# Ordering of q and k scratch loads against deferred follow-up steps in the per-slot program order

A Trainium2 kernel in raw Bass, reviewed for correctness before it was run.

## The reference

~~~python
import numpy as np
import jax
import jax.numpy as jnp
def _softmax(x, axis=-1):
    return jax.nn.softmax(x, axis=axis)
def _gelu(x):
    return jax.nn.gelu(x, approximate=True)
def _silu(x):
    return jax.nn.silu(x)
def _sigmoid(x):
    return jax.nn.sigmoid(x)
def _layernorm(x, axis=-1, eps=1e-05):
    m = jnp.mean(x, axis=axis, keepdims=True)
    v = jnp.var(x, axis=axis, keepdims=True)
    return (x - m) / jnp.sqrt(v + eps)
def _scatter_add(tgt, idx, src, axis=0):
    return tgt.at[idx].add(src)
def _segment_sum(src, seg, n):
    return jax.ops.segment_sum(src, seg, n)
kernel_name = 'mk_prb_d2_jaxref_r8_69645a'
def setup_inputs(seed: int=0):
    np.random.seed(seed)
    _w = jnp.asarray
    def _L0_attn_setup():
        import jax, jax.numpy as jnp
        import numpy as np
        EMBED = 512
        NUM_Q_HEADS = 32
        NUM_KV_HEADS = 8
        HEAD_DIM = EMBED // NUM_Q_HEADS
        N_REP = 4
        key = jax.random.key(seed)
        k_x, k_q, k_k, k_v, k_o = jax.random.split(key, 5)
        B, T = (2, 256)
        kv_dim = HEAD_DIM * NUM_KV_HEADS
        s = 1.0 / np.sqrt(EMBED)
        return {'x': jax.random.normal(k_x, (B, T, EMBED), dtype=jnp.float32), 'Wq': jax.random.normal(k_q, (EMBED, EMBED), dtype=jnp.float32) * s, 'Wk': jax.random.normal(k_k, (kv_dim, EMBED), dtype=jnp.float32) * s, 'Wv': jax.random.normal(k_v, (kv_dim, EMBED), dtype=jnp.float32) * s, 'Wo': jax.random.normal(k_o, (EMBED, EMBED), dtype=jnp.float32) * s}
    _L0_attn_in = _L0_attn_setup()
    def _L0_ffn_setup():
        import jax, jax.numpy as jnp
        import numpy as np
        HIDDEN_SIZE = 512
        D_FF = 4 * HIDDEN_SIZE
        BATCH, SEQ = (2, 256)
        key = jax.random.key(seed)
        k0, k1, k2, k3, k4 = jax.random.split(key, 5)
        scale = 0.02
        return {'hidden_states': jax.random.normal(k0, (BATCH, SEQ, HIDDEN_SIZE), dtype=jnp.float32), 'W1': jax.random.normal(k1, (HIDDEN_SIZE, D_FF), dtype=jnp.float32) * scale, 'fc1_bias': jax.random.normal(k2, (D_FF,), dtype=jnp.float32) * scale, 'W2': jax.random.normal(k3, (D_FF, HIDDEN_SIZE), dtype=jnp.float32) * scale, 'fc2_bias': jax.random.normal(k4, (HIDDEN_SIZE,), dtype=jnp.float32) * scale}
    _L0_ffn_in = _L0_ffn_setup()
    def _L1_attn_setup():
        import jax, jax.numpy as jnp
        import numpy as np
        HIDDEN = 512
        N_HEADS = 32
        N_KV = 8
        HEAD_DIM = HIDDEN // N_HEADS
        Q_PER_KV = N_HEADS // N_KV
        SEQ = 256
        ROPE_BASE = 1000000.0
        POS_SCALE = 1.0
        SM_SCALE = 1.0 / HEAD_DIM
        BLOCK = 64
        LOCAL_BLOCKS = 16
        VERT_STRIDE = 8
        def _blocksparse_mask(seq_len):
            nb = seq_len // BLOCK
            qb = np.arange(nb)[:, None]
            kb = np.arange(nb)[None, :]
            bmask = (kb <= qb) & ((qb - kb < LOCAL_BLOCKS) | ((kb + 1) % VERT_STRIDE == 0))
            emask = np.kron(bmask, np.ones((BLOCK, BLOCK), dtype=bool))
            i = np.arange(seq_len)
            emask &= i[:, None] >= i[None, :]
            return jnp.asarray(emask)
        def _rope(x, cos, sin):
            x1, x2 = jnp.split(x, 2, axis=-1)
            rot = jnp.concatenate([-x2, x1], axis=-1)
            return x * cos[None, :, None, :] + rot * sin[None, :, None, :]
        key = jax.random.key(seed)
        k1, k2, k3, k4, k5 = jax.random.split(key, 5)
        qkv_out = (N_HEADS + 2 * N_KV) * HEAD_DIM
        return {'hidden_states': jax.random.normal(k1, (1, SEQ, HIDDEN), dtype=jnp.float32), 'w_qkv': jax.random.normal(k2, (qkv_out, HIDDEN), dtype=jnp.float32) * 0.02, 'b_qkv': jnp.zeros((qkv_out,), dtype=jnp.float32), 'w_dense': jax.random.normal(k3, (HIDDEN, HIDDEN), dtype=jnp.float32) * 0.02, 'b_dense': jnp.zeros((HIDDEN,), dtype=jnp.float32)}
    _L1_attn_in = _L1_attn_setup()
    def _L1_ffn_setup():
        import jax, jax.numpy as jnp
        import numpy as np
        M = 512
        K = 512
        def _make_2to4_mask(key, shape):
            scores = jax.random.normal(key, shape)
            g = scores.reshape(shape[0], shape[1] // 4, 4)
            rank = jnp.argsort(jnp.argsort(-jnp.abs(g), axis=-1), axis=-1)
            return (rank < 2).reshape(shape).astype(jnp.float32)
        key = jax.random.key(seed)
        k_x, k_w12, k_b12, k_w3, k_b3, k_m = jax.random.split(key, 6)
        x = jax.random.normal(k_x, (4, 256, K), dtype=jnp.float32)
        w12_dense = jax.random.normal(k_w12, (2 * M, K), dtype=jnp.float32) * (1.0 / np.sqrt(K))
        mask12 = _make_2to4_mask(k_m, (2 * M, K))
        w12 = w12_dense * mask12
        b12 = jax.random.normal(k_b12, (2 * M,), dtype=jnp.float32) * 0.01
        w3 = jax.random.normal(k_w3, (M, M), dtype=jnp.float32) * (1.0 / np.sqrt(M))
        b3 = jax.random.normal(k_b3, (M,), dtype=jnp.float32) * 0.01
        return {'x': x, 'w12': w12, 'b12': b12, 'w3': w3, 'b3': b3}
    _L1_ffn_in = _L1_ffn_setup()
    _d = {'L0_attn_x': _L0_attn_in['x'], 'L0_attn_Wq': _L0_attn_in['Wq'], 'L0_attn_Wk': _L0_attn_in['Wk'], 'L0_attn_Wv': _L0_attn_in['Wv'], 'L0_attn_Wo': _L0_attn_in['Wo'], 'L0_ffn_W1': _L0_ffn_in['W1'], 'L0_ffn_fc1_bias': _L0_ffn_in['fc1_bias'], 'L0_ffn_W2': _L0_ffn_in['W2'], 'L0_ffn_fc2_bias': _L0_ffn_in['fc2_bias'], 'L1_attn_w_qkv': _L1_attn_in['w_qkv'], 'L1_attn_b_qkv': _L1_attn_in['b_qkv'], 'L1_attn_w_dense': _L1_attn_in['w_dense'], 'L1_attn_b_dense': _L1_attn_in['b_dense'], 'L1_ffn_w12': _L1_ffn_in['w12'], 'L1_ffn_b12': _L1_ffn_in['b12'], 'L1_ffn_w3': _L1_ffn_in['w3'], 'L1_ffn_b3': _L1_ffn_in['b3']}
    _x0 = _d['L0_attn_x']
    _d['L0_attn_x'] = jax.random.normal(jax.random.fold_in(jax.random.key(seed), 1), (4, 256, 512), dtype=_x0.dtype)
    del _x0
    return _d
def reference(L0_attn_x, L0_attn_Wq, L0_attn_Wk, L0_attn_Wv, L0_attn_Wo, L0_ffn_W1, L0_ffn_fc1_bias, L0_ffn_W2, L0_ffn_fc2_bias, L1_attn_w_qkv, L1_attn_b_qkv, L1_attn_w_dense, L1_attn_b_dense, L1_ffn_w12, L1_ffn_b12, L1_ffn_w3, L1_ffn_b3):
    def _L0_attn_ref(x, Wq, Wk, Wv, Wo):
        import jax, jax.numpy as jnp
        import numpy as np
        EMBED = 512
        NUM_Q_HEADS = 32
        NUM_KV_HEADS = 8
        HEAD_DIM = EMBED // NUM_Q_HEADS
        N_REP = 4
        B, T, C = x.shape
        q = (x @ Wq.T).reshape(B, T, NUM_Q_HEADS, HEAD_DIM).transpose(0, 2, 1, 3)
        k = (x @ Wk.T).reshape(B, T, NUM_KV_HEADS, HEAD_DIM).transpose(0, 2, 1, 3)
        v = (x @ Wv.T).reshape(B, T, NUM_KV_HEADS, HEAD_DIM).transpose(0, 2, 1, 3)
        k = jnp.repeat(k, N_REP, axis=1)
        v = jnp.repeat(v, N_REP, axis=1)
        scale = 1.0 / np.sqrt(HEAD_DIM).astype(np.float32)
        attn = jnp.einsum('bhqd,bhkd->bhqk', q, k) * scale
        attn = jax.nn.softmax(attn, axis=-1)
        out = jnp.einsum('bhqk,bhkd->bhqd', attn, v)
        out = out.transpose(0, 2, 1, 3).reshape(B, T, C)
        return out @ Wo.T
    def _L0_ffn_ref(hidden_states, W1, fc1_bias, W2, fc2_bias):
        import jax, jax.numpy as jnp
        import numpy as np
        HIDDEN_SIZE = 512
        D_FF = 4 * HIDDEN_SIZE
        BATCH, SEQ = (2, 256)
        orig_shape = hidden_states.shape
        x = hidden_states.astype(jnp.float32).reshape(-1, HIDDEN_SIZE)
        h = jax.nn.gelu(x @ W1 + fc1_bias)
        out = (h @ W2).reshape(orig_shape).astype(hidden_states.dtype)
        return out + fc2_bias
    def _L1_attn_ref(hidden_states, w_qkv, b_qkv, w_dense, b_dense):
        import jax, jax.numpy as jnp
        import numpy as np
        HIDDEN = 512
        N_HEADS = 32
        N_KV = 8
        HEAD_DIM = HIDDEN // N_HEADS
        Q_PER_KV = N_HEADS // N_KV
        SEQ = 256
        ROPE_BASE = 1000000.0
        POS_SCALE = 1.0
        SM_SCALE = 1.0 / HEAD_DIM
        BLOCK = 64
        LOCAL_BLOCKS = 16
        VERT_STRIDE = 8
        def _blocksparse_mask(seq_len):
            nb = seq_len // BLOCK
            qb = np.arange(nb)[:, None]
            kb = np.arange(nb)[None, :]
            bmask = (kb <= qb) & ((qb - kb < LOCAL_BLOCKS) | ((kb + 1) % VERT_STRIDE == 0))
            emask = np.kron(bmask, np.ones((BLOCK, BLOCK), dtype=bool))
            i = np.arange(seq_len)
            emask &= i[:, None] >= i[None, :]
            return jnp.asarray(emask)
        def _rope(x, cos, sin):
            x1, x2 = jnp.split(x, 2, axis=-1)
            rot = jnp.concatenate([-x2, x1], axis=-1)
            return x * cos[None, :, None, :] + rot * sin[None, :, None, :]
        B, S, _ = hidden_states.shape
        qkv = jnp.einsum('bsh,oh->bso', hidden_states, w_qkv) + b_qkv
        qkv = qkv.reshape(B, S, N_KV, Q_PER_KV + 2, HEAD_DIM)
        q = qkv[:, :, :, :Q_PER_KV].reshape(B, S, N_HEADS, HEAD_DIM)
        k = qkv[:, :, :, Q_PER_KV]
        v = qkv[:, :, :, Q_PER_KV + 1]
        inv_freq = 1.0 / ROPE_BASE ** (jnp.arange(0, HEAD_DIM, 2, dtype=jnp.float32) / HEAD_DIM)
        t = jnp.arange(S, dtype=jnp.float32) * POS_SCALE
        freqs = jnp.outer(t, inv_freq)
        emb = jnp.concatenate([freqs, freqs], axis=-1)
        cos, sin = (jnp.cos(emb), jnp.sin(emb))
        q = _rope(q, cos, sin)
        k = _rope(k, cos, sin)
        k = jnp.repeat(k, Q_PER_KV, axis=2)
        v = jnp.repeat(v, Q_PER_KV, axis=2)
        mask = _blocksparse_mask(S)
        scores = jnp.einsum('bqhd,bkhd->bhqk', q, k) * SM_SCALE
        scores = jnp.where(mask[None, None], scores, jnp.finfo(scores.dtype).min)
        probs = jax.nn.softmax(scores, axis=-1)
        ctx = jnp.einsum('bhqk,bkhd->bqhd', probs, v).reshape(B, S, HIDDEN)
        out = jnp.einsum('bsh,oh->bso', ctx, w_dense) + b_dense
        return out
    def _L1_ffn_ref(x, w12, b12, w3, b3):
        import jax, jax.numpy as jnp
        import numpy as np
        M = 512
        K = 512
        def _make_2to4_mask(key, shape):
            scores = jax.random.normal(key, shape)
            g = scores.reshape(shape[0], shape[1] // 4, 4)
            rank = jnp.argsort(jnp.argsort(-jnp.abs(g), axis=-1), axis=-1)
            return (rank < 2).reshape(shape).astype(jnp.float32)
        x12 = jnp.einsum('bsk,mk->bsm', x, w12) + b12
        x1, x2 = jnp.split(x12, 2, axis=-1)
        x4 = jax.nn.silu(x1) * x2
        return jnp.einsum('bsm,nm->bsn', x4, w3) + b3
    x = L0_attn_x
    xn = _layernorm(x, axis=-1)
    x = x + _L0_attn_ref(xn, L0_attn_Wq, L0_attn_Wk, L0_attn_Wv, L0_attn_Wo) + _L0_ffn_ref(xn, L0_ffn_W1, L0_ffn_fc1_bias, L0_ffn_W2, L0_ffn_fc2_bias)
    xn = _layernorm(x, axis=-1)
    x = x + _L1_attn_ref(xn, L1_attn_w_qkv, L1_attn_b_qkv, L1_attn_w_dense, L1_attn_b_dense) + _L1_ffn_ref(xn, L1_ffn_w12, L1_ffn_b12, L1_ffn_w3, L1_ffn_b3)
    return x
_drawn_inputs = setup_inputs
def setup_inputs(seed=0):
    import zlib
    import numpy as np
    out = dict(_drawn_inputs(seed))
    spreads = {'L1_attn_b_qkv': (0.0, 0.1), 'L1_attn_b_dense': (0.0, 0.1)}
    factors = {'L0_ffn_fc1_bias': 5.357, 'L0_ffn_fc2_bias': 2.883, 'L1_ffn_b12': 8.0, 'L1_ffn_b3': 6.458}
    for name, (base, spread) in spreads.items():
        noise = np.random.default_rng([zlib.crc32(name.encode()), seed]).standard_normal(out[name].shape)
        drawn = base * np.exp(spread * noise) if base else spread * noise
        out[name] = jnp.asarray(drawn.astype(out[name].dtype))
    for name, factor in factors.items():
        out[name] = (out[name] * factor).astype(out[name].dtype)
    return out
~~~

## The kernel before

This version passed the check below.

Parts that the change does not touch are left out, as marked.

~~~python
from contextlib import ExitStack
import numpy as np
import concourse.bass as bass
from concourse import mybir
F32 = mybir.dt.float32
F32R = mybir.dt.float32r
BF16 = mybir.dt.bfloat16
I32 = mybir.dt.int32
ALU = mybir.AluOpType
ACT = mybir.ActivationFunctionType
AX = mybir.AxisListType
P = 128
B, T, D = 4, 256, 512
HD = 16
NH, NKV = 32, 8
REP = NH // NKV
KT = D // P
QKV = (NH + 2 * NKV) * HD
S = 4
UH = NH // S
TT = T // P
NT = B * TT
LU = B * S
UNITS = 2 * LU
ROWS = 96
MROW = 96
EPS = 1e-5
SCALES = (1.0 / 4.0, 1.0 / 16.0)
MASKED = -1e38
GUESS = 0x5F3759DF
CHUNKS = (2048 // P, 512 // P)
PIECE = 512
RAW = 4
MT_SLOT = 5
RING = 3
ST_BANKS = (0, 1)
WORK_BANKS = (2, 3, 4, 5, 7)
PV_BANK = 6
HID = 4
HT = 4
COST = {"up": 681, "down": 681, "wo": 693, "qkv": 363, "xn": 440, "v": 220, "st": 233, "m": 235, "mt": 110, "pv": 995}
def halves(x):
    return {"up": 4, "down": 2, "wo": 4, "qkv": 8}.get(x[0], 1)
def parts(x):
    return [("part", x, p) for p in range(halves(x) - 1)] + [x]
def slot_of(n):
    return n % RING
def half_tiles(L, h):
    ns = sorted((B * L + 2 * h, B * L + 2 * h + 1), key=slot_of)
    return [TT * (n % B) + t for n in ns for t in range(TT)]
def cost(x):
    return COST.get((x[1] if x[0] == "part" else x)[0], 0)
def spread(slots, fill, weights):
    total = sum(map(cost, fill)) + sum(cost(x) for slot in slots for x in slot)
    done, k, upto = 0.0, 0, 0.0
    for slot, w in zip(slots, weights):
        upto += total * w / sum(weights)
        done += sum(map(cost, slot))
        while k < len(fill) and (cost(fill[k]) == 0 or done + cost(fill[k]) / 2 <= upto):
            slot.append(fill[k])
            done += cost(fill[k])
            k += 1
    slots[-1] += fill[k:]
    return slots
def followers(x):
    if x[0] == "xn":
        return [(1, ("drain", x))]
    if x[0] == "qkv" and direct(x):
        return [(1, ("drain", x)), (1, ("store",) + x[1:])]
    if x[0] == "qkv":
        return [(1, ("drain", x)), (2, ("turn", x)), (4, ("round", x)), (4, ("store",) + x[1:])]
    if x[0] == "up" and x[1] == 0 and x[2] % 2 == 1:
        c = x[2]
        if c == 1:
            return [(0, ("hidden", 0, 0)), (0, ("hidden", 0, 1)), (10, ("hidden_lo", 0, 0)), (11, ("hidden_lo", 0, 1))]
        return [(0, ("hidden", 0, c - 1)), (0, ("hidden", 0, c)), (1, ("hidden_lo", 0, c - 1)), (2, ("hidden_lo", 0, c))]
    if x[0] == "up" and x[1] == 1:
        c = x[2]
        if x[3] == 0:
            return [(0, ("gate", c))]
        return [(0, ("hidden", 1, c)), (2, ("hidden_hi", 1, c)), (3, ("hidden_lo", 1, c))]
    if x[0] == "down":
        return [(1, ("add",) + x[1:])]
    if x[0] == "split":
        return [(1, ("low", x))]
    return []
def with_followers(slots):
    due = [[] for _ in range(len(slots) + 5)]
    o = []
    for g, slot in enumerate(slots):
        head = [k for k, x in enumerate(slot) if x[0] in ("st", "m", "mt", "mrow")]
        cut = head[-1] + 1 if head else 0
        for x in slot[:cut] + due[g] + slot[cut:]:
            o.append(x)
            for d, y in followers(x):
                if d == 0:
                    o.append(y)
                else:
                    due[g + d].append(y)
    for left in due[len(slots):]:
        o += left
    return o
def split(L, what, *ks):
    return [("split", L, what, k) for k in ks]
def start_slots():
    o = [[("stats", 0, 0), ("root", 0, 0), ("rstd", 0, 0), ("ln", 0)] + split(0, "attn", 4, 5)]
    o += [[("xn", 0, 0), ("xn", 0, 1)] + split(0, "attn", 0, 1)]
    o += [[("stats", 0, 1), ("root", 0, 1), ("rstd", 0, 1), ("ln", 1)]]
    o += [parts(("qkv", 0, 2)) + split(0, "attn", 2, 3)]
    o += [parts(("qkv", 0, 0))]
    o += [[("xn", 1, 0), ("xn", 1, 1)] + split(0, "up", 0, 1)]
    o += [parts(("qkv", 0, 1)) + [("v", 0)]]
    o += [parts(("up", 0, 0, 0)) + [("load_q", 2), ("fill", 0)], parts(("up", 0, 1, 0))]
    ms = spread([[("m", 0, i)] for i in range(8)], parts(("qkv", 1, 2)), [1] * 8)
    later = parts(("qkv", 1, 0))
    ms += spread([[("m", 1, i)] for i in range(4)], later, [1] * 4)
    ms[1].append(("fill", 1))
    ms[4].append(("fill", 2))
    ms[7].append(("mrow", 0))
    ms[8] += [("mt", 0), ("load_bias",)]
    ms[9] += split(0, "up", 2, 3)
    ms[10] += split(0, "down", 0, 1)
    return o + ms
def unit_slots(u):
    L, v = divmod(u, LU)
    n, s = divmod(u, S)
    b = n - B * L
    slots = [[("st", u, i)] for i in range(8)]
    for i in range(8):
        if i < 4 and u + 1 < UNITS:
            slots[i].append(("m", u + 1, i + 4))
        if i >= 4 and u + 2 < UNITS:
            slots[i].append(("m", u + 2, i - 4))
        if i == MT_SLOT and u + 1 < UNITS:
            slots[i] += [("mt", u + 1), ("mrow", u + 1)]
    if s == 2 and n + 1 < 2 * B:
        slots[0].append(("load_k", n + 1, 0))
    if s == 0 and n > 0:
        slots[0].append(("load_k", n, 1))
    if 0 < u < UNITS - 2:
        slots[0].append(("load_q", u + 2))
    if u > 0:
        slots[1].append(("pv", u - 1, 1))
        slots[2].append(("norm", u - 1, 0))
        slots[3] += [("norm", u - 1, 1), ("norm", u - 1, 2)]
        slots[4].append(("norm", u - 1, 3))
        slots[5].append(("ctx", u - 1))
    slots[5].append(("pv", u, 0))
    if s == 0 and n > 0:
        slots[2].append(("v", n))
    fill = []
    if u < LU - 1:
        p = u + 1
        fill += parts(("up", 0, 2 * p, 0)) + parts(("up", 0, 2 * p + 1, 0))
    else:
        c, j = divmod(u - (LU - 1), 2)
        if c < 2 * CHUNKS[1]:
            fill += parts(("up", 1, c, j))
    if u == 0:
        slots[5].append(("bias",))
        slots[2].append(("stats", 0, 2, 0))
        slots[3].append(("stats", 0, 2, 1))
        for j in range(3):
            slots[4 + j].append(("newton", 0, 2, j))
    if u == 1:
        slots[2].append(("stats", 0, 3, 0))
        slots[3].append(("stats", 0, 3, 1))
        for j in range(3):
            slots[4 + j].append(("newton", 0, 3, j))
    if s == 0 and B <= n + 2 < 2 * B:
        c = n + 2 - B
        slots[2].append(("stats", 1, c, 0))
        slots[4].append(("stats", 1, c, 1))
        for j in range(3):
            slots[5 + j].append(("newton", 1, c, j))
    if s == 3 and n + 2 < 2 * B:
        for c in ((0, 1, 2) if n == 0 else (n + 2,)):
            slots[2 if n else 2 * c].append(("plus", c // B, TT * (c % B)))
            slots[4 if n else 2 * c + 1].append(("plus", c // B, TT * (c % B) + 1))
    if s == 2 and n + 2 < 2 * B:
        slots[2].append(("ln", n + 2))
        slots[4].append(("xn", n + 2, 0))
        slots[5].append(("xn", n + 2, 1))
    if u < LU:
        fill += [x for t in range(HT) for x in parts(("down", 0, u, t))]
    else:
        q, t = divmod(v - 3, 4)
        if 0 <= q < CHUNKS[1] - 1:
            fill += parts(("down", 1, q, t))
        if u == UNITS - 1:
            for t, i in enumerate((2, 3, 5, 6)):
                slots[i] += parts(("down", 1, q, t))
    if s == 3 and n + 2 < 2 * B:
        k = 4 if u == LU - 1 else len(fill)
        fill[k:k] = parts(("qkv", n + 2, 2))
    if s == 0 and 0 < n < 2 * B - 1:
        fill += parts(("qkv", n + 1, 0))
    if s == 2 and n + 1 < 2 * B:
        fill += parts(("qkv", n + 1, 1))
    if s == 1 and n > 0:
        k = 8 if u < LU else 0
        fill = fill[:k] + parts(("wo", n - 1, 0)) + parts(("wo", n - 1, 1)) + fill[k:]
    if u < LU - 2:
        slots[4] += split(0, "up", 2 * u + 4, 2 * u + 5)
    if 0 < u < LU:
        slots[1] += split(0, "down", 2 * u, 2 * u + 1)
    if u < S:
        slots[7] += split(0, "attn", 6 + u)
    if LU - 6 <= u < LU - 3:
        k = (2, 0, 1)[u - (LU - 6)]
        slots[7] += split(1, "attn", 2 * k, 2 * k + 1)
    if u in (LU + 1, LU + 2):
        k = 6 + 2 * (u - LU - 1)
        slots[3] += split(1, "attn", k)
        slots[7] += split(1, "attn", k + 1)
    if u == LU - 2:
        slots[5] += split(1, "up", 0, 1)
    if u >= LU and v < CHUNKS[1] * 4 - 2:
        slots[5] += split(1, "up", v + 2)
    if u >= LU and v % 4 == 2:
        slots[6] += split(1, "down", 2 * (v // 4), 2 * (v // 4) + 1)
    return spread(slots, fill, WEIGHTS[L])
WEIGHTS = ((1, 1, 1, 1.3, 1.3, 1, 1, 1), (1, 1, 1, 1.3, 1.3, 1, 1, 1))
def end_slots():
    u, n = UNITS - 1, 2 * B - 1
    a, b = parts(("wo", n, 0)), parts(("wo", n, 1))
    return [[("pv", u, 1), ("norm", u, 0), ("norm", u, 1), ("norm", u, 2), ("norm", u, 3), ("ctx", u)] + a[:3] + b[:3], a[3:] + b[3:]]
def program_order():
    slots = start_slots()
    for u in range(UNITS):
        slots += unit_slots(u)
    o = with_followers(slots + end_slots())
    for tile in range(NT):
        k = max(k for k, x in enumerate(o) if adds_to(x) == (1, tile))
        rows = [j for j, x in enumerate(o) if j > k and x[0] == "mrow"]
        o.insert((rows[0] if rows else k) + 1, ("out", tile))
    return o
def adds_to(x):
    if x[0] == "wo":
        return x[1] // B, TT * (x[1] % B) + x[2]
    if x[0] == "plus":
        return x[1], x[2]
    if x[0] == "add":
        L, p, t = x[1:]
        return L, half_tiles(L, 2 * p // CHUNKS[L])[t]
    return None
def work_banks(order, wk):
    bank, before, user = {}, {}, {}
    taken, recent = set(), list(WORK_BANKS)
    for step in order:
        x = step[1] if step[0] == "part" else step
        if (x in wk or x[0] == "up") and x not in bank:
            k = [k for k in recent if k not in taken][0]
            recent.remove(k)
            recent.append(k)
            bank[x], before[x] = k, user.get(k)
            user[k] = x
            taken.add(k)
        y = emptied_by(step)
        if y:
            taken.remove(bank[y])
            recent.remove(bank[y])
            recent.append(bank[y])
    return bank, before
def direct(x):
    return x[0] == "qkv" and x[1] < B
def emptied_by(step):
    if step[0] in ("m", "mt", "v", "wo") or step[0] == "qkv" and not direct(step):
        return step
    if step[0] == "drain" and (step[1][0] == "xn" or direct(step[1])):
        return step[1]
    if step[0] == "add":
        return ("down",) + step[1:]
    if step[0] == "gate":
        return "up", 1, step[1], 0
    if step[0] == "hidden":
        return ("up",) + step[1:] + (step[1],)
    return None
def low_on_dve(x):
    return x[1] == 1 or x[2] != "up" or x[3] >= 24
def numbered(order, *kinds):
    return {x: k for k, x in enumerate(x for x in order if x[0] in kinds)}
def build(nc, x_in, attn_w, up_w, down_w, up_b, qkv_b, out_b, rope, out):
    order = program_order()
    wk = numbered(order, "m", "mt", "xn", "qkv", "v", "wo", "down")
    em = {x: k for k, x in enumerate(y for y in map(emptied_by, order) if y and y[0] != "up" and (y[0] != "qkv" or direct(y)))}
    cp = numbered(order, "xn", "qkv")
    sp = numbered(order, "split")
    pls = numbered(order, "plus")
    lows = [x[1] for x in order if x[0] == "low"]
    lo_dve = {x: k for k, x in enumerate(x for x in lows if low_on_dve(x))}
    lo_pool = {x: k for k, x in enumerate(x for x in lows if not low_on_dve(x))}
    stg = numbered(order, "store")
    stt = {("stats",) + x[1:]: k for x, k in numbered(order, "root").items()}
    ups = numbered(order, "up")
    hids = numbered(order, "hidden")
    hips = {x: k for k, x in enumerate(x for x in order if x[0] == "qkv" and x[1] >= B)}
    rounds = {x: k for k, x in enumerate(x[1] for x in order if x[0] == "round")}
    bank_of, before = work_banks(order, wk)
    add_before, latest = {}, {}
# ... lines 301 to 312 left out
    qscr = nc.dram_tensor("q_parts", (2 * B, S, 2 * HD, UH * T), F32, kind="Internal").ap()
    kscr = nc.dram_tensor("k_parts", (2 * B, 4, HD, NKV * T), F32, kind="Internal").ap()
    with ExitStack() as ctx:
        def sb(name, shape, dt=F32):
            return ctx.enter_context(nc.sbuf_tensor(name, shape, dt))
        def sem(name):
            return ctx.enter_context(nc.semaphore(name))
        banks = ctx.enter_context(nc.psum_tensor("banks", [P, 8, 512], F32))
# ... lines 321 to 447 left out
        def piece(L, what, k):
# ... lines 449 to 454 left out
            if what == "up":
                c, j = (k, 0) if L == 0 else divmod(k, 2)
                slot = k % 2
                return up_w[L][c % CHUNKS[L]][:, j * PIECE:(j + 1) * PIECE], [w_up[:, slot, h, :] for h in range(2)]
            return down_w[L][k % CHUNKS[L]], [w_down[:, k % 2, h, :] for h in range(2)]
        def wait_weights_free(eng, L, what, k):
# ... lines 461 to 472 left out
        IDENT, K_ZERO, ONES_V, ALL_MADE, EARLY = 3, 4, 5, 8, 6
        block = ctx.enter_context(nc.Block())
        @block.sync
        def _(sp_):
# ... lines 477 to 485 left out
            for x in order:
                if x[0] == "load_bias":
                    for k, to in enumerate((bias_out[:, 0, :], bias_out[:, 1, :], bias_more)):
                        sp_.dma_start(to, out_b[k]).then_inc(bias_loaded, 16)
                if x[0] == "store":
# ... lines 491 to 513 left out
                    else:
                        for j in range(2):
                            dst = kscr[n].rearrange("(h e) d (g t) -> e (d g) h t", e=2, g=NKV)[j]
                            sp_.dma_start(dst, stage[:, k % 2, :, 0, :].bitcast(F32)).then_inc(staged[k % 2], 16)
                if x[0] == "load_q":
                    u = x[1]
                    n, s, f = unit(u)
# ... lines 521 to 524 left out
                    for e in range(2):
                        sp_.dma_start(q_sb[32 * e:32 * e + 32, u % RING, :, :].rearrange("p g t -> p (g t)").bitcast(F32),
                                      qscr[n, s]).then_inc(q_loaded[u % RING], 16)
                if x[0] == "load_k":
                    _, n, f = x
                    k = stg[("store", n, 2)]
# ... lines 531 to 534 left out
                    sp_.dma_start(k_sb[0:4 * HD, 4 * f:4 * f + 4, :].rearrange("p g t -> p (g t)").bitcast(F32),
                                  kscr[n].rearrange("q d x -> (q d) x")[:, g]).then_inc(k_loaded[f], 16)
                if x[0] == "mrow":
                    u = x[1]
                    sp_.wait_ge(wk_emptied, em[("mt", u)] + 1)
                    if u >= RING:
                        sp_.wait_ge(st_filled, st_index(u - RING, 7) + 1)
# ... lines 542 to 553 left out
        def _(pool):
# ... lines 555 to 588 left out
            for x in order:
                if x[0] == "low":
# ... lines 591 to 603 left out
                    elif EARLY + 2 <= k and k + RAW < len(pieces) or k in (EARLY - RAW, EARLY - RAW + 1):
                        load(k + RAW)
                if x[0] == "st" and x[1] >= LU:
                    _, u, i = x
                    tri = probs[:, i, 0:512 if i < 4 else 2 * P].rearrange("p (r t) -> p r t", r=2)[:, :, 0:P]
# ... lines 609 to 658 left out
        def _(pe):
# ... lines 660 to 663 left out
            def three(out_ap, lhs, rhs, first, stop, **kw):
                for j, (a, b_) in enumerate(((0, 0), (1, 0), (0, 1))):
                    mm = nc.tensor.matmul(out_ap, lhs(a), rhs(b_), start=first and j == 0, stop=stop and j == 2, **kw)
                return mm
            pe.wait_ge(made, IDENT)
            for step in order:
# ... lines 670 to 702 left out
                if x[0] == "m":
# ... lines 704 to 724 left out
                    mm.then_inc(wk_filled, 1)
                if x[0] == "mt":
                    u = x[1]
                    n, s, f = unit(u)
                    k = work(x)
                    pe.wait_ge(wk_emptied, em[("m", u, 7)] + 1)
                    nc.tensor.transpose(banks[0:TT * UH, k, 0:P], neg_max[:, s, :, :].rearrange("p h t -> p (h t)"),
                                        ident[:, :]).then_inc(wk_filled, 1)
                if x[0] == "st":
                    _, u, i = x
                    n, s, f = unit(u)
# ... lines 736 to 783 left out
                if x[0] == "up":
                    _, L, c, j = x
                    n0, n1 = sorted((B * L + 2 * (c // CHUNKS[L]), B * L + 2 * (c // CHUNKS[L]) + 1), key=slot_of)
                    a, b_ = slot_of(n0), slot_of(n1)
                    slot = (c + j) % 2 if L == 0 else j
                    k = work(x) if opens else bank_of[x]
                    if opens:
# ... lines 791 to 793 left out
                    for q in mine(range(KT)):
                        mm = three(banks[:, k, :].rearrange("p (n t) -> p n t", n=2),
                                   lambda e: w_up[:, slot, e, q * P:q * P + P],
                                   lambda e: xnT[:, a:b_ + 1:b_ - a, e, q, :], q == 0, q == KT - 1)
                    if closes:
# ... lines 799 to 813 left out
        def _(act):
            for x in order:
# ... lines 816 to 865 left out
                if x[0] == "round":
# ... lines 867 to 872 left out
                    nc.scalar.copy(stage[:, k % 2, 0, 0:w, :], rot_b[:, 0:w, :]).then_inc(rot_hi, 1)
                if x[0] == "st":
                    _, u, i = x
                    n, s, f = unit(u)
# ... lines 877 to 922 left out
        def _(dve):
# ... lines 924 to 928 left out
            for x in order:
# ... lines 930 to 936 left out
                if x[0] == "stats":
                    L = x[1]
# ... lines 939 to 1031 left out
                if x[0] == "m":
# ... lines 1033 to 1036 left out
                    if n:
                        dve.wait_ge(wk_filled, wk[("mt", u - S)] + 1)
                    w = T if n < B or t == 1 else P
                    if n >= B:
# ... lines 1041 to 1049 left out
                    nc.vector.tensor_reduce(neg_max[:, s, 2 * g:2 * g + 2, t],
                                            banks[:, bank_of[x], :].rearrange("p (r t) -> p r t", r=2)[:, :, 0:w],
                                            AX.X, ALU.max, negate=True).then_inc(wk_emptied, 1)
                if x[0] == "mt":
                    u = x[1]
                    dve.wait_ge(wk_filled, wk[x] + 1)
# ... lines 1056 to 1111 left out
_PERM_HEAD = [[4 * (4 * (s // 2) + g) + 2 * (s % 2) + r for g in range(4) for r in range(2)] for s in range(S)]
# ... lines 1113 to 1146 left out
def kernel(**inputs):
# ... lines 1148 to 1151 left out
    a = {k: nc.dram_tensor(f"in_{k}", v.shape, F32, kind="ExternalInput").ap() for k, v in arrays.items()}
    out = nc.dram_tensor("out", (B, T, D), F32, kind="ExternalOutput").ap()
# ... lines 1154 to 1158 left out
~~~

## The change

The scheduler puts follow-up steps (drains, stores, adds) that fall due in a slot behind that slot's leading critical steps. The change counts `load_k` and `load_q` among those leading steps. The sync queue then issues the prefetch of a later unit's q or k before it blocks on a deferred store that is waiting for a drain. The arithmetic and the set of steps stay the same; only the emission order moves.

~~~diff
--- before.py
+++ after.py
@@ -87,9 +87,9 @@
 def with_followers(slots):
     due = [[] for _ in range(len(slots) + 5)]
     o = []
     for g, slot in enumerate(slots):
-        head = [k for k, x in enumerate(slot) if x[0] in ("st", "m", "mt", "mrow")]
+        head = [k for k, x in enumerate(slot) if x[0] in ("st", "m", "mt", "mrow", "load_k", "load_q")]
         cut = head[-1] + 1 if head else 0
         for x in slot[:cut] + due[g] + slot[cut:]:
             o.append(x)
             for d, y in followers(x):
~~~

## The check

The check is the build for the chip, then a run in the instruction-level simulator with its race detector on. The run must end, and the outputs must be finite and agree with the reference within bounds. The ways it can end:

A. it passes
B. a data race: two accesses to the same memory (SBUF, PSUM or DRAM) that nothing orders, a PSUM bank conflict among them
C. a semaphore race: a wait that different increments can meet, or an increment or clear that is not ordered with a wait and can change what the wait sees
D. deadlock or hang: instructions wait on each other for ever, whether the build finds the cycle, the simulator stops, or the run times out
E. NaN or inf turns up in an output or on the way
F. wrong values: finite, but they differ from the reference by more than the check allows
G. a read of memory that was never written or still holds another tile's data, or an access out of bounds
H. the build refuses the kernel: no space, an operand or instruction that the hardware rules do not allow, or a check of the builder such as low-precision accumulation
I. the chip stops the program with an error

## The review, before the run

**What moves.** `with_followers` emits `slot[:cut] + due[g] + slot[cut:]`, and `cut` lies just past the last head step. With `load_k` and `load_q` as head kinds, everything up to and including a load now precedes the follow-ups due in that slot. Both loads and every `store` run on the sync engine, which walks `order` in sequence. Any slot where a load meets the store that feeds it is therefore critical.

**Unit slots.** Loads appear only in `slots[0]`, directly after `st` and possibly `m`. Only their order against due steps changes.
- `load_k(n+1, 0)` sits in unit (n, 2). Its store follows `qkv(n+1, 2)`, which is in the fill of unit (n-1, 3), or in the first eight `ms` slots for n = 0. That store is due one slot later when direct and four later otherwise. Safe.
- `load_k(n, 1)` comes two units after `load_k(n, 0)`. Safe.
- `load_q` for (n+1, 0) sits in unit (n, 2). `qkv(n+1, 0)` is in unit (n, 0), or in the last `ms` slots for n = 0. Safe.
- `load_q` for (n+1, 2) sits in unit (n+1, 0). `qkv(n+1, 1)` is in unit (n, 2), with all of unit (n, 3) in between. Safe.
- A load reusing a ring slot should wait for `st` of unit u-3, as `mrow` does with `st_index(u - RING, 7)`. A load two units ahead then depends on the previous unit, not on the store it now overtakes.

**Start slots.** One more load stands here, in slot 7: `parts(("up", 0, 0, 0)) + [("load_q", 2), ("fill", 0)]`.
- Slot 6 is `parts(("qkv", 0, 1)) + [("v", 0)]`.
- `qkv(0, 1)` is direct (n = 0 < B), so its followers are `(1, ("drain", x)), (1, ("store",) + x[1:])`. Both land in `due[7]`.
- Before, slot 7 held no head kind, since its steps are `part`, `up`, `load_q` and `fill`. So `cut = 0`, and the order was drain, store(0,1), up, load_q(2), fill.
- Now `load_q` is at index 4, so `cut = 5`. The order is three up parts, up, load_q(2), drain, store(0,1), fill.

Unit 2 is n = 0, s = 2. The load reads `qscr[n, s]`, that is `qscr[0, 2]`. Each `qkv(n, j)` with j below 2 covers two of the four unit groups, so `qscr[0, 2]` is filled by store(0,1).

Stores are numbered (0,2) = 0, (0,0) = 1, (0,1) = 2. Store 2 signals `staged[k % 2]`, which is `staged[0]`. The visible K store adds 16 per DMA to that semaphore after its two DMAs.

The load's own wait is in a hidden line. The `load_k` twin looks up `stg[("store", n, 2)]`, so a wait for store 2's full count on `staged[0]` is the natural form. The sync engine then waits for increments from DMAs that stand later in its own instruction stream. The Trainium skill (DMA: Bandwidth & Descriptors) says the issuing sequencer does the semaphore wait before dispatch, so nothing later on that queue can pass it.

The sync engine stops there. No later `load_q`, `load_k`, `mrow` or store is issued, the matching `q_loaded` count never arrives, and the tensor engine's `st` steps starve.

If the hidden wait were not tied to store 2, the load would instead read unwritten DRAM or race with the store. It could not be correct either way.

**Banks.** up(0,0,0) now opens before `qkv(0,1)` is drained. At that point only the qkv bank is taken, because the xn drains ran in slot 6 and `v` releases itself. Two of five work banks are in use, so `work_banks` finds one. The order of non-up emptied steps is unchanged, and `em` and `before` are rebuilt from the new order.

**Shapes and numerics.** No operand, dtype, tile or formula changes.

**Least trust:** `load_q(2)` in start slot 7, now ahead of store(0,1) on the same queue.

Chances: A 3%, B 2%, C 1%, D 90%, E 0.5%, F 0.5%, G 2%, H 1%, I 0%.

Forecast: D

## The result

The version deadlocked.

~~~text
DeadlockException: Deadlock detected!
simulate(): machine quiescent with 23 timeline(s) still parked — deadlock:
  core 0 I-1603: parked on DeviceAcquire { device: Engine { engine: PE, component: WAIT_STAGE }, role: OTHER, parts: DeviceParts { mask: 65535, mode: 0 } }
  core 0 I-1603: parked on SemWait { wait: SyncWait { sync_type: semaphore, id: 132, ant_name: Some("m_loaded0"), wait_mode: sem_ge_imm, wait_value: Some(16), wait_reg: None }, receive_overhead_ns: 29 }
  core 0 I-1605: parked on DeviceAcquire { device: Engine { engine: PE, component: WAIT_STAGE }, role: OTHER, parts: DeviceParts { mask: 65535, mode: 0 } }
  core 0 I-1606: parked on DeviceAcquire { device: Engine { engine: PE, component: WAIT_STAGE }, role: OTHER, parts: DeviceParts { mask: 65535, mode: 0 } }
  core 0 I-1609: parked on DeviceAcquire { device: Engine { engine: PE, component: WAIT_STAGE }, role: OTHER, parts: DeviceParts { mask: 65535, mode: 0 } }
  core 0 I-480: parked on SemWait { wait: SyncWait { sync_type: semaphore, id: 115, ant_name: Some("hi_split"), wait_mode: sem_ge_imm, wait_value: Some(13), wait_reg: None }, receive_overhead_ns: 8 }
  core 0 I-5816: parked on SemWait { wait: SyncWait { sync_type: semaphore, id: 125, ant_name: Some("staged0"), wait_mode: sem_ge_imm, wait_value: Some(32), wait_reg: None }, receive_overhead_ns: 8 }
  core 0 I-5818: parked on DeviceAcquire { device: Engine { engine: Activation, component: WAIT_STAGE }, role: OTHER, parts: DeviceParts { mask: 65535, mode: 0 } }
  core 0 I-5820: parked on DeviceAcquire { device: Engine { engine: Activation, component: WAIT_STAGE }, role: OTHER, parts: DeviceParts { mask: 65535, mode: 0 } }
  core 0 I-5822: parked on DeviceAcquire { device: Engine { engine: Activation, component: WAIT_STAGE }, role: OTHER, parts: DeviceParts { mask: 65535, mode: 0 } }
  core 0 I-5824: parked on DeviceAcquire { device: Engine { engine: Activation, component: WAIT_STAGE }, role: OTHER, parts: DeviceParts { mask: 65535, mode: 0 } }
  core 0 I-5827: parked on DeviceAcquire { device: Engine { engine: Activation, component: WAIT_STAGE }, role: OTHER, parts: DeviceParts { mask: 65535, mode: 0 } }
  core 0 I-7445: parked on SemWait { wait: SyncWait { sync_type: semaphore, id: 122, ant_name: Some("wk_filled"), wait_mode: sem_ge_imm, wait_value: Some(24), wait_reg: None }, receive_overhead_ns: 7 }
  core 0 I-7447: parked on DeviceAcquire { device: Engine { engine: DVE, component: WAIT_STAGE }, role: OTHER, parts: DeviceParts { mask: 65535, mode: 0 } }
[cut]
~~~

## The repair

A later version passed the same check. Against the failing version:

~~~diff
--- before.py
+++ after.py
@@ -71,30 +71,30 @@
         return [(1, ("drain", x)), (2, ("turn", x)), (4, ("round", x)), (4, ("store",) + x[1:])]
     if x[0] == "up" and x[1] == 0 and x[2] % 2 == 1:
         c = x[2]
         if c == 1:
             return [(0, ("hidden", 0, 0)), (0, ("hidden", 0, 1)), (10, ("hidden_lo", 0, 0)), (11, ("hidden_lo", 0, 1))]
         return [(0, ("hidden", 0, c - 1)), (0, ("hidden", 0, c)), (1, ("hidden_lo", 0, c - 1)), (2, ("hidden_lo", 0, c))]
     if x[0] == "up" and x[1] == 1:
         c = x[2]
         if x[3] == 0:
-            return [(0, ("gate", c))]
-        return [(0, ("hidden", 1, c)), (2, ("hidden_hi", 1, c)), (3, ("hidden_lo", 1, c))]
+            return [(1, ("gate", c))]
+        return [(1, ("hidden", 1, c)), (3, ("hidden_hi", 1, c)), (4, ("hidden_lo", 1, c))]
     if x[0] == "down":
         return [(1, ("add",) + x[1:])]
     if x[0] == "split":
         return [(1, ("low", x))]
     return []
 def with_followers(slots):
     due = [[] for _ in range(len(slots) + 5)]
     o = []
     for g, slot in enumerate(slots):
-        head = [k for k, x in enumerate(slot) if x[0] in ("st", "m", "mt", "mrow", "load_k", "load_q")]
+        head = [k for k, x in enumerate(slot) if x[0] in ("st", "m", "mt", "mrow")]
         cut = head[-1] + 1 if head else 0
         for x in slot[:cut] + due[g] + slot[cut:]:
             o.append(x)
             for d, y in followers(x):
                 if d == 0:
                     o.append(y)
                 else:
                     due[g + d].append(y)
     for left in due[len(slots):]:
~~~

## Which parts matter

Each of these was run through the same check:

- only the part of the repair at lines 80 to 81 (from `return [(0, ("gate", c))]`) of the failing version: deadlocked, as before
- only the part of the repair at lines 91 to 91 (from `head = [k for k, x in enumerate(slot) if x[0] in ("st", "m", "mt", "mr`) of the failing version: passed the check

## Why

**The fault.** The `head` list in `with_followers` gained `"load_k", "load_q"`. Only one place before the first unit is affected: start slot 7, counting from 0, which is `parts(("up", 0, 0, 0)) + [("load_q", 2), ("fill", 0)]`.

Slot 6 holds `parts(("qkv", 0, 1)) + [("v", 0)]`. Since `qkv(0, 1)` is direct, `followers` puts its `drain` and `store` one slot later, in `due[7]`. The emission is `slot[:cut] + due[g] + slot[cut:]`.

- Before the change no head kind stood in slot 7, so `cut` was 0. The order was drain, store(0,1), the four `up` steps, `load_q(2)`, `fill`.
- After it, `load_q` at index 4 makes `cut` 5. The order is the four `up` steps, `load_q(2)`, drain, store(0,1), `fill`.

Both the store and the load belong to the sync engine, which walks `order` in sequence. Unit 2 is n = 0, s = 2, so the load reads `qscr[0, 2]`, which comes from a q store of n = 0. Stores are numbered (0,2) = 0, (0,0) = 1, (0,1) = 2. In code order the waiter is now `load_q(2)`, and behind it on the same queue stands the holder, store(0,1). The engine waits for something only it can issue later. The load's wait itself is in lines left out (521 to 524). That it counts store(0,1) is an inference, which the result fits.

**How the message follows.** `mrow(0)` was appended to `ms[7]`, so it also stands behind `load_q(2)` on the sync engine.

- PE is parked on `m_loaded0` for 16. That fits `st(0, 0)`, the first step to need the row that `mrow(0)` should load; the increment is in lines left out.
- DVE is parked on `wk_filled` for 24. The steps counted in `wk` before the first unit are four `xn`, five `qkv`, one `v`, twelve `m` and one `mt`, which make 23. The 24th is `m(1, 4)`, which unit 0 places directly after `st(0, 0)`. PE therefore cannot reach it, and DVE starves.
- I-5816 is parked on `staged0` for 32. The queued entries printed next to it are on Activation. By `staged[k % 2]` in the visible branch, even-numbered stores signal `staged0`, and store 2 is the first of them held up.

**The repair.** Restoring `head` to `("st", "m", "mt", "mrow")` removes the fault. `cut` is 0 in slot 7 again, and store(0,1) precedes the load. The runs decide this: that line alone passed, while the new `gate` and `hidden` delays alone deadlocked as before. Those delays have nothing to do with the fault. The repair is a cure, because it removes the backward wait from the sync engine's program.

**Not settled.**
- The printed message is cut, and no line of it is plainly the sync engine's own wait.
- The visible K branch alone would add 32 to `staged0` for store 0. The wait for 32 therefore depends on branches of `store` that are left out, and which step issues it is not shown.
- The wait on `hi_split` for 13 fits the thirteenth split, `("split", 0, "up", 4)` in slot 4 of unit 0, since twelve splits stand before the first unit; the lines that raise it and wait on it are left out.
- Whether the loads inside the units could safely go ahead of their slots' follow-ups is not shown. A narrower repair, keeping the new head kinds and moving `load_q(2)` to a later start slot, was not run.

## On a chip

On a chip the program would most likely hang too: the sync engine would sit at a wait whose increments come from a store later in its own stream. This rests on the emission order in the code and on the Trainium skill page DMA: Bandwidth & Descriptors, which says that semaphore waits happen on the issuing sequencer before dispatch; no chip run is shown.

## The review in hindsight

The review was right in letter and in place. The step that decided it was computing `cut` for the one start slot that holds a load: "Now `load_q` is at index 4, so `cut = 5`", set beside `due[7]`, which holds store(0,1) on the same engine. It did not stop at the unit slots, where the load sits in `slots[0]` and the feeding store is older.

One detail was off. It expected PE's `st` to starve because "the matching `q_loaded` count never arrives". The printed PE wait is on `m_loaded0`. The nearer chain runs through `mrow(0)`, which the review did list among the steps never issued: it is in `ms[7]`, and `st(0, 0)` needs its row before the first step of unit 2, `m(2, 0)`, which stands in slot 4 of unit 0. The order of steps in `start_slots` and `unit_slots` shows that.

## What to carry to other kernels

When a scheduler rule that reorders steps is widened, apply it to every slot that holds the new kind, the irregular start-up slots included, and write out the order each engine then sees. A load and the store that feeds it, issued by one engine, must keep store before load: a wait that needs an increment from a later instruction of the same engine can never be met. The parked semaphores may belong to engines downstream, so count their wait values back to a step before naming the culprit.
